# A change to a kernel

A Trainium2 kernel in raw Bass. Each change is traced through the code before it is run; then its result is given, and at the end why.

## The inputs

From the reference program:

~~~python
kernel_name = 'mk_cond_seq_d1_seqx_r4_b5667f'
_drawn_inputs = setup_inputs
def setup_inputs(seed: int=0):
    np.random.seed(seed)
    _w = jnp.asarray
    def _rec_inputs():
        import jax
        import jax.numpy as jnp
        _rk = jax.random.key(seed)
        x = -1.528e-05 + 0.9999 * jax.random.normal(jax.random.fold_in(_rk, 1), (4, 512, 512), jnp.float32)
        _lenS = 512 - jax.random.randint(jax.random.fold_in(_rk, 7), (4,), 0, max(1, 512 // 4) + 1, jnp.int32)
        _lenS2 = 512 - jax.random.randint(jax.random.fold_in(_rk, 8), (4,), 0, max(1, 512 // 4) + 1, jnp.int32)
        itok_B_1_2 = jax.random.randint(jax.random.fold_in(_rk, 11), (4,), 1, 3, jnp.int32)
        return (x, itok_B_1_2)
    x, itok_B_1_2 = _rec_inputs()
    def _L0_cond_setup():
        import jax, jax.numpy as jnp
        import numpy as np
        B, S, H = (8, 512, 512)
        BN = 256
        E = 3
        LN_EPS = 1e-05
        key = jax.random.key(seed)
        ks = jax.random.split(key, 8)
        stream = jax.random.randint(ks[0], (B,), 0, E, dtype=jnp.int32)
        hidden_states = jax.random.normal(ks[1], (B, S, H), dtype=jnp.float32)
        W_down = jax.random.normal(ks[2], (E, H, BN), dtype=jnp.float32) * 0.02
        b_down = jnp.zeros((E, BN), dtype=jnp.float32)
        W_up = jax.random.normal(ks[3], (E, BN, H), dtype=jnp.float32) * 0.02
        b_up = jnp.zeros((E, H), dtype=jnp.float32)
        ln_w = jnp.ones((E, H), dtype=jnp.float32)
        ln_b = jnp.zeros((E, H), dtype=jnp.float32)
        return {'stream': stream, 'hidden_states': hidden_states, 'W_down': W_down, 'b_down': b_down, 'W_up': W_up, 'b_up': b_up, 'ln_w': ln_w, 'ln_b': ln_b}
    _L0_cond_all = _L0_cond_setup()
    _L0_cond_in = {k: v for k, v in _L0_cond_all.items() if k in ('W_down', 'b_down', 'W_up', 'b_up', 'ln_w', 'ln_b')}
    del _L0_cond_all
    return {'x': x, 'itok_B_1_2': itok_B_1_2, 'L0_cond_W_down': _L0_cond_in['W_down'], 'L0_cond_b_down': _L0_cond_in['b_down'], 'L0_cond_W_up': _L0_cond_in['W_up'], 'L0_cond_b_up': _L0_cond_in['b_up'], 'L0_cond_ln_w': _L0_cond_in['ln_w'], 'L0_cond_ln_b': _L0_cond_in['ln_b']}
def setup_inputs(seed=0):
    import zlib
    import numpy as np
    out = dict(_drawn_inputs(seed))
    spreads = {'L0_cond_b_down': (0.0, 0.416),
     'L0_cond_b_up': (0.0, 0.1),
     'L0_cond_ln_w': (1.0, 0.2),
     'L0_cond_ln_b': (0.0, 0.1)}
    factors = {}
    for name, (base, spread) in spreads.items():
        noise = np.random.default_rng([zlib.crc32(name.encode()), seed]).standard_normal(out[name].shape)
        drawn = base * np.exp(spread * noise) if base else spread * noise
        out[name] = jnp.asarray(drawn.astype(out[name].dtype))
    for name, factor in factors.items():
        out[name] = (out[name] * factor).astype(out[name].dtype)
    return out
~~~

## The kernel

This version passes the check below.

~~~python
from contextlib import ExitStack
import concourse.bass as bass
from concourse import mybir
F32 = mybir.dt.float32
F32R = mybir.dt.float32r
ACT = mybir.ActivationFunctionType
ALU = mybir.AluOpType
P = 128
WARM_UP_PRODUCTS = 12
EPS = 1e-5
DMA = 16
BIAS_PAD = 64
def conditional_adapter_kernel(
    nc: bass.Bass,
    x_cols: bass.AP,
    expert_of_batch: bass.AP,
    weights: bass.AP,
    ln_rows: bass.AP,
    out: bass.AP,
):
    B, _, _, HALF, S = x_cols.shape
    KT = 2 * HALF
    H = KT * P
    BN = (weights.shape[2] - BIAS_PAD) // (2 * KT * P) * P
    JT = BN // P
    TT = S // P
    BIAS0 = KT * BN
    WD_END = BIAS0 + 8
    WU0 = BIAS0 + BIAS_PAD
    WROW = WU0 + JT * H
    assert WROW == weights.shape[2] and JT + KT <= 8
    assert (B, KT, JT, TT) == (4, 4, 2, 4) and H <= 512 and S <= 512
    out_rows = out.rearrange("b (p t) h -> b p t h", t=TT)
    LAST = B - 1
    with ExitStack() as ctx:
        def sb(name, shape, dt=F32):
            return ctx.enter_context(nc.sbuf_tensor(name, shape, dt, align_bytes=64))
        def sem(name):
            return ctx.enter_context(nc.semaphore(name))
        x_raw = sb("x_raw", [P, B, KT, S])
        w_raw = sb("w_raw", [P, B, WROW])
        ln_gb = sb("ln_gb", [P, B, 2, H])
        x_res = sb("x_res", [P, 2, KT, S])
        x_hi = sb("x_hi", [P, 2, KT, S], F32R)
        x_lo = sb("x_lo", [P, 2, KT, S], F32R)
        wd_hi = sb("wd_hi", [P, 2, KT, BN], F32R)
        wd_lo = sb("wd_lo", [P, 2, KT, BN], F32R)
        wu_hi = sb("wu_hi", [P, 2, JT, H], F32R)
        wu_lo = sb("wu_lo", [P, 2, JT, H], F32R)
        hid_hi = sb("hid_hi", [P, 2, JT, S], F32R)
        hid_lo = sb("hid_lo", [P, 2, JT, S], F32R)
        result = sb("result", [P, 2, TT, H])
        stats = sb("stats", [P, 2, TT, 6])
        mean_var = sb("mean_var", [P, 2, TT, 2])
        var_eps = sb("var_eps", [P, 2, TT])
        rstd = sb("rstd", [P, 2, TT])
        minus_half = sb("minus_half", [P, TT])
        ident = sb("ident", [P, P])
        hid_ps = ctx.enter_context(nc.psum_tensor("hid_ps", [P, 2, JT, S], F32))
        y_ps = ctx.enter_context(nc.psum_tensor("y_ps", [P, TT, H], F32))
        def raw_wd(b, k0, k1):
            return w_raw[:, b, k0 * BN:k1 * BN].rearrange("q (k n) -> q k n", n=BN)
        def raw_wu(b, j0, j1):
            return w_raw[:, b, WU0 + j0 * H:WU0 + j1 * H].rearrange("q (j n) -> q j n", n=H)
        def bias_down(b, j):
            return w_raw[:, b, BIAS0 + j:BIAS0 + j + 1]
        def bias_up(b, k):
            return w_raw[:, b, BIAS0 + JT + k:BIAS0 + JT + k + 1]
        x_in = [[sem(f"x_in{b}{c}") for c in range(2)] for b in range(B)]
        first_wd_in = [sem(f"first_wd_in{c}") for c in range(2)]
        wd_in = [first_wd_in[1]] + [sem(f"wd_in{b}") for b in range(1, B)]
        wu_in = [sem(f"wu_in{b}") for b in range(B)]
        ln_in = [sem(f"ln_in{b}") for b in range(B)]
        stored = [[sem(f"stored{b}{c}") for c in range(2)] for b in range(LAST)]
        stored_last = [sem(f"stored_last{t}") for t in range(TT)]
        ident_zero = sem("ident_zero")
        ident_done = sem("ident_done")
        half_done = sem("half_done")
        first_wd_lo_done = sem("first_wd_lo_done")
        wd_lo_done = sem("wd_lo_done")
        wu_lo_done = sem("wu_lo_done")
        x_lo_done = sem("x_lo_done")
        rstd_done = sem("rstd_done")
        shifted = sem("shifted")
        first_wd_hi_done = sem("first_wd_hi_done")
        wd_hi_done = sem("wd_hi_done")
        wu_hi_done = sem("wu_hi_done")
        x_hi_done = sem("x_hi_done")
        x_res_done = sem("x_res_done")
        hid_hi_done = sem("hid_hi_done")
        hid_done = sem("hid_done")
        scaled = sem("scaled")
        early_x_hi_done = sem("early_x_hi_done")
        early_x_lo_done = sem("early_x_lo_done")
        hid_lo_done = sem("hid_lo_done")
        stats_done = sem("stats_done")
        mean_done = sem("mean_done")
        var_done = sem("var_done")
        centred = sem("centred")
        norm_done = sem("norm_done")
        last_norm_done = sem("last_norm_done")
        hid_ps_done = sem("hid_ps_done")
        res_placed = sem("res_placed")
        y_done = sem("y_done")
        EARLY = KT + HALF
        def psum_of_half(half):
            return LAST % 2 if half == 0 else 1 - LAST % 2
        def half_tokens(half):
            return slice(half * S // 2, (half + 1) * S // 2)
        SHARED_T = 1
        LAST_ON_DVE = [t for t in range(TT) if t != SHARED_T]
        block = ctx.enter_context(nc.Block())
        @block.sync
        def _(sp):
            expert = [sp.value_load(expert_of_batch[0:1, 0:1], min_val=0, max_val=weights.shape[0] - 1)]
            def row_of(b):
                return weights[bass.ds(expert[b], 1), :, :].rearrange("e q n -> (e q) n")
            def load_x(b, c):
                ks = slice(HALF * c, HALF * (c + 1))
                sp.dma_start(x_raw[:, b, ks, :], x_cols[b, c]).then_inc(x_in[b][c], DMA)
            def load_wd(b):
                sp.dma_start(w_raw[:, b, 0:WD_END], row_of(b)[:, 0:WD_END]).then_inc(wd_in[b], DMA)
            def load_wu(b):
                sp.dma_start(w_raw[:, b, WU0:WROW], row_of(b)[:, WU0:WROW]).then_inc(wu_in[b], DMA)
            def load_ln(b):
                sp.dma_start(ln_gb[:, b, :, :].rearrange("q a h -> q (a h)"),
                             ln_rows[bass.ds(expert[b], 1), :].to_broadcast([P, 2 * H])).then_inc(ln_in[b], DMA)
            def store(b):
                for c in range(2):
                    ts = slice(2 * c, 2 * c + 2)
                    sp.wait_ge(norm_done, TT * b + 2 * c + 2)
                    sp.dma_start(out_rows[b, :, ts, :], result[:, b % 2, ts, :]).then_inc(stored[b][c], DMA)
            sp.dma_start(w_raw[:, 0, 0:HALF * BN], row_of(0)[:, 0:HALF * BN]).then_inc(first_wd_in[0], DMA)
            sp.dma_start(w_raw[:, 0, HALF * BN:WD_END], row_of(0)[:, HALF * BN:WD_END]).then_inc(first_wd_in[1], DMA)
            load_wu(0)
            load_x(1, 0)
            load_x(1, 1)
            _, others = nc.values_load_multi_w_load_instructions(
                expert_of_batch[0:1, 1:B], engines=(mybir.EngineType.SP,), min_val=0, max_val=weights.shape[0] - 1)
            expert.extend(others)
            for b in range(1, B):
                if b > 1:
                    load_x(b, 0)
                    load_x(b, 1)
                load_wd(b)
                load_wu(b)
                load_ln(b - 1)
            load_ln(LAST)
            for b in range(LAST):
                store(b)
            for t in range(TT):
                if t == SHARED_T:
                    sp.wait_ge(shifted, 1)
                else:
                    sp.wait_ge(last_norm_done, LAST_ON_DVE.index(t) + 1)
                sp.dma_start(out_rows[LAST, :, t, :], result[:, LAST % 2, t, :]).then_inc(stored_last[t], DMA)
            for b in range(LAST):
                for c in range(2):
                    sp.wait_ge(stored[b][c], DMA)
            for t in range(TT):
                sp.wait_ge(stored_last[t], DMA)
        @block.gpsimd
        def _(pool):
            def lo_x(b, k):
                pool.wait_ge(x_hi_done, 2 * (b - 1) + k // HALF)
                nc.gpsimd.tensor_tensor(x_lo[:, b % 2, k, :], x_raw[:, b, k, :], x_hi[:, b % 2, k, :].bitcast(F32),
                                        ALU.subtract).then_inc(x_lo_done, 1)
            def lo_wd(b, c):
                pool.wait_ge(wd_hi_done, b)
                p, k0, k1 = b % 2, HALF * c, HALF * (c + 1)
                nc.gpsimd.tensor_tensor(wd_lo[:, p, k0:k1, :], raw_wd(b, k0, k1), wd_hi[:, p, k0:k1, :].bitcast(F32),
                                        ALU.subtract).then_inc(wd_lo_done, 1)
            def lo_wu(b, j):
                pool.wait_ge(wu_hi_done, b + 1)
                nc.gpsimd.tensor_tensor(wu_lo[:, b % 2, j, :], raw_wu(b, j, j + 1)[:, 0, :],
                                        wu_hi[:, b % 2, j, :].bitcast(F32), ALU.subtract).then_inc(wu_lo_done, 1)
            def inverse_std(b, t0, t1):
                pool.wait_ge(var_done, TT * b + t1)
                nc.gpsimd.tensor_tensor(rstd[:, b % 2, t0:t1], var_eps[:, b % 2, t0:t1], minus_half[:, t0:t1],
                                        ALU.pow).then_inc(rstd_done, t1 - t0)
            nc.gpsimd.memset(ident[:], 0.0).then_inc(ident_zero, 1)
            nc.gpsimd.memset(minus_half[:], -0.5).then_inc(half_done, 1)
            pool.wait_ge(ident_zero, 1)
            nc.gpsimd.affine_select(out=ident[:], in_=ident[:], compare_op=ALU.not_equal, fill=1.0, base=0,
                                    pattern=[[-1, P]], channel_multiplier=1).then_inc(ident_done, 1)
            pool.wait_ge(half_done, 1)
            pool.wait_ge(first_wd_hi_done, 1)
            nc.gpsimd.tensor_tensor(wd_lo[:, 0, :, P:BN], raw_wd(0, 0, KT)[:, :, P:BN],
                                    wd_hi[:, 0, :, P:BN].bitcast(F32), ALU.subtract).then_inc(first_wd_lo_done, 1)
            for b in range(B):
                for j in range(JT):
                    lo_wu(b, j)
                if b < LAST:
                    if b:
                        lo_x(b + 1, 0)
                        lo_x(b + 1, 1)
                    if b:
                        lo_wd(b + 1, 0)
                    lo_x(b + 1, 2)
                    lo_x(b + 1, 3)
                    if not b:
                        lo_wd(b + 1, 0)
                    lo_wd(b + 1, 1)
                    inverse_std(b, 0, 2)
                    inverse_std(b, 2, TT)
            for t in range(3):
                inverse_std(LAST, t, t + 1)
            pool.wait_ge(scaled, 1)
            nc.gpsimd.tensor_tensor(result[:, LAST % 2, SHARED_T, :], result[:, LAST % 2, SHARED_T, :],
                                    ln_gb[:, LAST, 1, :], ALU.add).then_inc(shifted, 1)
            inverse_std(LAST, 3, TT)
        @block.scalar
        def _(act):
            def hi_x(b, c):
                p, ks = b % 2, slice(HALF * c, HALF * (c + 1))
                act.wait_ge(x_in[b][c], DMA)
                if b >= 2 and c == 0:
                    act.wait_ge(hid_ps_done, JT * (b - 1))
                nc.scalar.activation(x_hi[:, p, ks, :], x_raw[:, b, ks, :], ACT.Copy).then_inc(x_hi_done, 1)
            def hi_wd(b):
                act.wait_ge(wd_in[b], DMA)
                nc.scalar.activation(wd_hi[:, b % 2, :, :], raw_wd(b, 0, KT), ACT.Copy).then_inc(wd_hi_done, 1)
            def hi_wu(b):
                act.wait_ge(wu_in[b], DMA)
                if b >= 2:
                    act.wait_ge(y_done, TT * (b - 1))
                nc.scalar.activation(wu_hi[:, b % 2, :, :], raw_wu(b, 0, JT), ACT.Copy).then_inc(wu_hi_done, 1)
            def residual(b):
                act.wait_ge(wd_in[b], DMA)
                if b >= 2:
                    act.wait_ge(res_placed, TT * (b - 1))
                for k in range(KT):
                    act.wait_ge(x_in[b][k // HALF], DMA)
                    nc.scalar.activation(x_res[:, b % 2, k, :], x_raw[:, b, k, :], ACT.Identity,
                                         bias=bias_up(b, k)).then_inc(x_res_done, 1)
            def gelu(b, j):
                p = b % 2
                act.wait_ge(hid_ps_done, JT * b + j + 1)
                nc.scalar.activation(hid_hi[:, p, j, :], hid_ps[:, p, j, :], ACT.Gelu,
                                     bias=bias_down(b, j)).then_inc(hid_hi_done, 1)
                nc.scalar.activation(hid_ps[:, p, j, :], hid_ps[:, p, j, :], ACT.Gelu,
                                     bias=bias_down(b, j)).then_inc(hid_done, 1)
            def gelu_half(half, j):
                p, q, tokens = LAST % 2, psum_of_half(half), half_tokens(half)
                act.wait_ge(hid_ps_done, JT * (LAST + half) + j + 1)
                nc.scalar.activation(hid_hi[:, p, j, tokens], hid_ps[:, q, j, 0:S // 2], ACT.Gelu,
                                     bias=bias_down(LAST, j)).then_inc(hid_hi_done, 1)
                nc.scalar.activation(hid_ps[:, q, j, 0:S // 2], hid_ps[:, q, j, 0:S // 2], ACT.Gelu,
                                     bias=bias_down(LAST, j)).then_inc(hid_done, 1)
            for c in range(2):
                act.dma_start(x_raw[:, 0, HALF * c:HALF * (c + 1), :], x_cols[0, c]).then_inc(x_in[0][c], DMA)
            nc.scalar.preload_act_table(ACT.Gelu)
            for c in range(2):
                act.wait_ge(first_wd_in[c], DMA)
            nc.scalar.activation(wd_hi[:, 0, :, P:BN], raw_wd(0, 0, KT)[:, :, P:BN],
                                 ACT.Copy).then_inc(first_wd_hi_done, 1)
            residual(0)
            hi_wu(0)
            gelu(0, 0)
            gelu(0, 1)
            hi_x(1, 1)
            hi_wd(1)
            for b in range(1, B):
                hi_wu(b)
                residual(b)
                if b < LAST:
                    hi_x(b + 1, 0)
                    hi_wd(b + 1)
                    gelu(b, 0)
                    gelu(b, 1)
                    hi_x(b + 1, 1)
            for half in range(2):
                for j in range(JT):
                    gelu_half(half, j)
            act.wait_ge(rstd_done, TT * LAST + SHARED_T + 1)
            act.wait_ge(centred, TT * LAST + SHARED_T + 1)
            nc.scalar.activation(result[:, LAST % 2, SHARED_T, :], y_ps[:, SHARED_T, :], ACT.Copy,
                                 scale=rstd[:, LAST % 2, SHARED_T:SHARED_T + 1]).then_inc(scaled, 1)
        @block.vector
        def _(dve):
            def split_x(b, k):
                p, n = b % 2, KT * b + k + 1
                dve.wait_ge(x_in[b][k // HALF], DMA)
                nc.vector.tensor_copy(x_hi[:, p, k, :], x_raw[:, b, k, :]).then_inc(early_x_hi_done, 1)
                dve.wait_ge(early_x_hi_done, n)
                nc.vector.tensor_tensor(x_lo[:, p, k, :], x_raw[:, b, k, :], x_hi[:, p, k, :].bitcast(F32),
                                        ALU.subtract).then_inc(early_x_lo_done, 1)
            def lo_hidden(b, j):
                p = b % 2
                dve.wait_ge(hid_done, JT * b + j + 1)
                nc.vector.tensor_tensor(hid_lo[:, p, j, :], hid_ps[:, p, j, :], hid_hi[:, p, j, :].bitcast(F32),
                                        ALU.subtract).then_inc(hid_lo_done, 1)
            def lo_hidden_half(half, j):
                p, q, tokens = LAST % 2, psum_of_half(half), half_tokens(half)
                dve.wait_ge(hid_done, JT * (LAST + half) + j + 1)
                nc.vector.tensor_tensor(hid_lo[:, p, j, tokens], hid_ps[:, q, j, 0:S // 2],
                                        hid_hi[:, p, j, tokens].bitcast(F32), ALU.subtract).then_inc(hid_lo_done, 1)
            def tile_stats(b, t):
                dve.wait_ge(y_done, TT * b + t + 1)
                nc.vector.bn_stats(stats[:, b % 2, t, :], y_ps[:, t, :]).then_inc(stats_done, 1)
            def moments(b, t):
                dve.wait_ge(stats_done, TT * b + t + 1)
                nc.vector.bn_aggr(mean_var[:, b % 2, t, :], stats[:, b % 2, t, :]).then_inc(mean_done, 1)
            def shift_var(b, t0, t1):
                dve.wait_ge(mean_done, TT * b + t1)
                nc.vector.tensor_scalar(var_eps[:, b % 2, t0:t1], mean_var[:, b % 2, t0:t1, 1], EPS, None,
                                        ALU.add).then_inc(var_done, t1 - t0)
            def centre(b, t):
                p = b % 2
                dve.wait_ge(mean_done, TT * b + t + 1)
                if t == 0:
                    dve.wait_ge(ln_in[b], DMA)
                nc.vector.scalar_tensor_tensor(out=y_ps[:, t, :], in0=y_ps[:, t, :], scalar=mean_var[:, p, t, 0:1],
                                               in1=ln_gb[:, b, 0, :], op0=ALU.subtract,
                                               op1=ALU.mult).then_inc(centred, 1)
            def finish(b, t):
                p, n = b % 2, TT * b + t + 1
                dve.wait_ge(rstd_done, n)
                dve.wait_ge(centred, n)
                if b >= 2:
                    dve.wait_ge(stored[b - 2][t // 2], DMA)
                nc.vector.scalar_tensor_tensor(out=result[:, p, t, :], in0=y_ps[:, t, :], scalar=rstd[:, p, t:t + 1],
                                               in1=ln_gb[:, b, 1, :], op0=ALU.mult, op1=ALU.add).then_inc(
                                                   last_norm_done if b == LAST else norm_done, 1)
            for k in range(KT):
                split_x(0, k)
            split_x(1, 0)
            for j in range(JT):
                lo_hidden(0, j)
            split_x(1, 1)
            for b in range(LAST):
                for t in range(0, TT, 2):
                    tile_stats(b, t)
                    tile_stats(b, t + 1)
                    moments(b, t)
                    moments(b, t + 1)
                    shift_var(b, t, t + 2)
                    centre(b, t)
                    centre(b, t + 1)
                if b + 1 < LAST:
                    finish(b, 0)
                    finish(b, 1)
                    lo_hidden(b + 1, 0)
                    finish(b, 2)
                    finish(b, 3)
                    lo_hidden(b + 1, 1)
                else:
                    finish(b, 0)
                    lo_hidden_half(0, 0)
                    finish(b, 1)
                    lo_hidden_half(0, 1)
                    finish(b, 2)
                    lo_hidden_half(1, 0)
                    finish(b, 3)
            for t in range(TT):
                tile_stats(LAST, t)
                moments(LAST, t)
                shift_var(LAST, t, t + 1)
                centre(LAST, t)
                if t in LAST_ON_DVE:
                    finish(LAST, t)
                if t == 0:
                    lo_hidden_half(1, 1)
        @block.tensor
        def _(pe):
            def warm_up():
                pe.wait_ge(ident_done, 1)
                for _ in range(WARM_UP_PRODUCTS):
                    nc.tensor.matmul(y_ps[:, 0, 0:P], ident[:], ident[:], start=True, stop=True)
            def down_whole(j):
                for k in range(KT):
                    if k % HALF == 0:
                        pe.wait_ge(x_in[0][k // HALF], DMA)
                        pe.wait_ge(first_wd_in[k // HALF], DMA)
                    last = nc.tensor.matmul(hid_ps[:, 0, j, :], raw_wd(0, k, k + 1)[:, 0, j * P:(j + 1) * P],
                                            x_raw[:, 0, k, :], start=(k == 0), stop=(k == KT - 1))
                last.then_inc(hid_ps_done, 1)
            def x_hi_ready(b, k):
                if KT * b + k < EARLY:
                    pe.wait_ge(early_x_hi_done, KT * b + k + 1)
                else:
                    pe.wait_ge(x_hi_done, 2 * (b - 1) + k // HALF)
            def x_lo_ready(b, k):
                if KT * b + k < EARLY:
                    pe.wait_ge(early_x_lo_done, KT * b + k + 1)
                else:
                    pe.wait_ge(x_lo_done, KT * (b - 1) + k + 1 - HALF)
            def wd_hi_ready(b):
                if b == 0:
                    pe.wait_ge(first_wd_hi_done, 1)
                else:
                    pe.wait_ge(wd_hi_done, b)
            def wd_lo_ready(b, k):
                if b == 0:
                    pe.wait_ge(first_wd_lo_done, 1)
                else:
                    pe.wait_ge(wd_lo_done, 2 * (b - 1) + k // HALF + 1)
            def down(b, j, first):
                p = b % 2
                cols = slice(j * P, (j + 1) * P)
                for k in range(KT):
                    if first:
                        wd_hi_ready(b)
                        x_hi_ready(b, k)
                    nc.tensor.matmul(hid_ps[:, p, j, :], wd_hi[:, p, k, cols], x_hi[:, p, k, :],
                                     start=(k == 0), stop=False)
                    if first:
                        x_lo_ready(b, k)
                    nc.tensor.matmul(hid_ps[:, p, j, :], wd_hi[:, p, k, cols], x_lo[:, p, k, :],
                                     start=False, stop=False)
                    if first:
                        wd_lo_ready(b, k)
                    last = nc.tensor.matmul(hid_ps[:, p, j, :], wd_lo[:, p, k, cols], x_hi[:, p, k, :],
                                            start=False, stop=(k == KT - 1))
                last.then_inc(hid_ps_done, 1)
            def down_half(half, j):
                b, p, q = LAST, LAST % 2, psum_of_half(half)
                cols = slice(j * P, (j + 1) * P)
                tokens = half_tokens(half)
                for k in range(KT):
                    if (half, j) == (0, 0):
                        wd_hi_ready(b)
                        x_hi_ready(b, k)
                    nc.tensor.matmul(hid_ps[:, q, j, 0:S // 2], wd_hi[:, p, k, cols], x_hi[:, p, k, tokens],
                                     start=(k == 0), stop=False)
                    if (half, j) == (0, 0):
                        x_lo_ready(b, k)
                    nc.tensor.matmul(hid_ps[:, q, j, 0:S // 2], wd_hi[:, p, k, cols], x_lo[:, p, k, tokens],
                                     start=False, stop=False)
                    if (half, j) == (0, 0):
                        wd_lo_ready(b, k)
                    last = nc.tensor.matmul(hid_ps[:, q, j, 0:S // 2], wd_lo[:, p, k, cols], x_hi[:, p, k, tokens],
                                            start=False, stop=(k == KT - 1))
                last.then_inc(hid_ps_done, 1)
            def place_residual(b, t):
                pe.wait_ge(x_res_done, KT * (b + 1))
                if b:
                    pe.wait_ge(norm_done, TT * (b - 1) + t + 1)
                for k in range(KT):
                    last = nc.tensor.matmul(y_ps[:, t, k * P:(k + 1) * P], x_res[:, b % 2, k, t * P:(t + 1) * P],
                                            ident[:], start=(k == 0), stop=False, is_transpose=True,
                                            skip_group_check=True)
                last.then_inc(res_placed, 1)
            def up(b, t, j):
                p = b % 2
                rows = slice(t * P, (t + 1) * P)
                n = JT * b + j + 1
                if b == LAST and t >= 2:
                    n += JT
                if t == 0 or (t == 2 and b == LAST):
                    pe.wait_ge(hid_hi_done, n)
                    pe.wait_ge(wu_hi_done, b + 1)
                    pe.wait_ge(wu_lo_done, JT * b + j + 1)
                nc.tensor.matmul(y_ps[:, t, :], hid_hi[:, p, j, rows], wu_hi[:, p, j, :],
                                 start=False, stop=False, skip_group_check=True)
                nc.tensor.matmul(y_ps[:, t, :], hid_hi[:, p, j, rows], wu_lo[:, p, j, :],
                                 start=False, stop=False, skip_group_check=True)
                if t == 0 or (t == 2 and b == LAST):
                    pe.wait_ge(hid_lo_done, n)
                last = nc.tensor.matmul(y_ps[:, t, :], hid_lo[:, p, j, rows], wu_hi[:, p, j, :],
                                        start=False, stop=(j == JT - 1), skip_group_check=True)
                if j == JT - 1:
                    last.then_inc(y_done, 1)
            warm_up()
            for b in range(LAST):
                if b == 0:
                    down_whole(0)
                else:
                    down(b, 0, True)
                down(b, 1, b == 0)
                for t in range(TT if b == 0 else 2):
                    place_residual(b, t)
                for t, j in [(0, 0), (1, 0), (0, 1), (1, 1)]:
                    up(b, t, j)
                for t in range(2, TT):
                    if b:
                        place_residual(b, t)
                    for j in range(JT):
                        up(b, t, j)
            down_half(0, 0)
            down_half(0, 1)
            down_half(1, 0)
            place_residual(LAST, 0)
            place_residual(LAST, 1)
            up(LAST, 0, 0)
            up(LAST, 0, 1)
            down_half(1, 1)
            up(LAST, 1, 0)
            up(LAST, 1, 1)
            for t in range(2, TT):
                place_residual(LAST, t)
                for j in range(JT):
                    up(LAST, t, j)
def kernel(x, itok_B_1_2, L0_cond_W_down, L0_cond_b_down, L0_cond_W_up, L0_cond_b_up, L0_cond_ln_w, L0_cond_ln_b):
    import numpy as np
    import concourse.bacc as bacc
    from concourse.bass_utils import run_bass_kernel_spmd
    x = np.asarray(x)
    B, S, H = x.shape
    E, _, BN = L0_cond_W_down.shape
    kt, jt, tt = H // P, BN // P, S // P
    by_partition = lambda a, n: np.asarray(a).reshape(E, n, P, -1).transpose(0, 2, 1, 3).reshape(E, P, -1)
    biases = np.concatenate([by_partition(L0_cond_b_down, jt), by_partition(L0_cond_b_up, kt)], axis=2)
    arrays = {
        "x_cols": np.ascontiguousarray(
            x.reshape(B, P, tt, 2, kt // 2, P).transpose(0, 3, 5, 4, 2, 1).reshape(B, 2, P, kt // 2, S)),
        "expert_of_batch": np.ascontiguousarray(np.asarray(itok_B_1_2).reshape(1, B)),
        "weights": np.concatenate([by_partition(L0_cond_W_down, kt),
                                   np.pad(biases, ((0, 0), (0, 0), (0, BIAS_PAD - jt - kt))),
                                   by_partition(L0_cond_W_up, jt)], axis=2),
        "ln_rows": np.concatenate([np.asarray(L0_cond_ln_w), np.asarray(L0_cond_ln_b)], axis=1),
    }
    nc = bacc.Bacc("TRN2", target_bir_lowering=False, num_devices=1)
    ins = [nc.dram_tensor(name, a.shape, mybir.dt.from_np(a.dtype), kind="ExternalInput").ap()
           for name, a in arrays.items()]
    out = nc.dram_tensor("out", (B, S, H), F32, kind="ExternalOutput").ap()
    conditional_adapter_kernel(nc, *ins, out)
    r = run_bass_kernel_spmd(nc, [arrays], core_ids=[0])
    return r.results[0]["out"]
~~~

## The check

Each version is built for the chip and then run in the instruction-level simulator with its race detector on. The run must end, and the outputs must be finite and agree with the reference within bounds. A version can fail by a data race, a semaphore race, a deadlock, NaN or inf, wrong values, a read of memory that it has not written, or a refusal by the build. The simulator fills memory that was never written with NaN and refuses most reads of bytes that still belong to an earlier tile. The race detector takes semaphore waits and drains, with what follows from them, as order. Queue order serves between TensorE's matmuls and transposes, except in the row-tile case below; on another engine it does not order a compute instruction's write after an earlier compute instruction's read, whatever the distance. It also counts as data races, when nothing orders them, two engines on one PSUM bank and 32-partition quadrant, reads included; two matmuls from different row tiles of one tiling mode into one bank and quadrant; and two Pool instructions in which different Q7 cores both read or both write the same 16 partitions, the cores being counted from each operand's start partition. A wait on an engine's compute instruction covers its earlier compute instructions. Most reads of SBUF or PSUM bytes last written under another tensor's name are refused, padding included.

## Change 1, to the kernel above

~~~diff
--- before.py
+++ after.py
@@ -108,7 +108,10 @@
         def half_tokens(half):
             return slice(half * S // 2, (half + 1) * S // 2)
         SHARED_T = 1
-        LAST_ON_DVE = [t for t in range(TT) if t != SHARED_T]
+        SPLIT_T = 2
+        DVE_COLS = slice(0, H // 2)
+        ACT_COLS = slice(H // 2, H)
+        LAST_ON_DVE = [0, 2, 3]
         block = ctx.enter_context(nc.Block())
         @block.sync
         def _(sp):
@@ -153,6 +156,8 @@
                     sp.wait_ge(shifted, 1)
                 else:
                     sp.wait_ge(last_norm_done, LAST_ON_DVE.index(t) + 1)
+                    if t == SPLIT_T:
+                        sp.wait_ge(shifted, 2)
                 sp.dma_start(out_rows[LAST, :, t, :], result[:, LAST % 2, t, :]).then_inc(stored_last[t], DMA)
             for b in range(LAST):
                 for c in range(2):
@@ -203,12 +208,16 @@
                     lo_wd(b + 1, 1)
                     inverse_std(b, 0, 2)
                     inverse_std(b, 2, TT)
-            for t in range(3):
-                inverse_std(LAST, t, t + 1)
+            inverse_std(LAST, 0, 1)
+            inverse_std(LAST, 1, 2)
             pool.wait_ge(scaled, 1)
             nc.gpsimd.tensor_tensor(result[:, LAST % 2, SHARED_T, :], result[:, LAST % 2, SHARED_T, :],
                                     ln_gb[:, LAST, 1, :], ALU.add).then_inc(shifted, 1)
+            inverse_std(LAST, 2, 3)
             inverse_std(LAST, 3, TT)
+            pool.wait_ge(scaled, 2)
+            nc.gpsimd.tensor_tensor(result[:, LAST % 2, SPLIT_T, ACT_COLS], result[:, LAST % 2, SPLIT_T, ACT_COLS],
+                                    ln_gb[:, LAST, 1, ACT_COLS], ALU.add).then_inc(shifted, 1)
         @block.scalar
         def _(act):
             def hi_x(b, c):
@@ -276,6 +285,11 @@
             act.wait_ge(centred, TT * LAST + SHARED_T + 1)
             nc.scalar.activation(result[:, LAST % 2, SHARED_T, :], y_ps[:, SHARED_T, :], ACT.Copy,
                                  scale=rstd[:, LAST % 2, SHARED_T:SHARED_T + 1]).then_inc(scaled, 1)
+            act.wait_ge(rstd_done, TT * LAST + SPLIT_T + 1)
+            act.wait_ge(centred, TT * LAST + SPLIT_T + 1)
+            act.wait_ge(stored[LAST - 2][SPLIT_T // 2], DMA)
+            nc.scalar.activation(result[:, LAST % 2, SPLIT_T, ACT_COLS], y_ps[:, SPLIT_T, ACT_COLS], ACT.Copy,
+                                 scale=rstd[:, LAST % 2, SPLIT_T:SPLIT_T + 1]).then_inc(scaled, 1)
         @block.vector
         def _(dve):
             def split_x(b, k):
@@ -313,14 +327,14 @@
                 nc.vector.scalar_tensor_tensor(out=y_ps[:, t, :], in0=y_ps[:, t, :], scalar=mean_var[:, p, t, 0:1],
                                                in1=ln_gb[:, b, 0, :], op0=ALU.subtract,
                                                op1=ALU.mult).then_inc(centred, 1)
-            def finish(b, t):
+            def finish(b, t, cols=slice(0, H)):
                 p, n = b % 2, TT * b + t + 1
                 dve.wait_ge(rstd_done, n)
                 dve.wait_ge(centred, n)
                 if b >= 2:
                     dve.wait_ge(stored[b - 2][t // 2], DMA)
-                nc.vector.scalar_tensor_tensor(out=result[:, p, t, :], in0=y_ps[:, t, :], scalar=rstd[:, p, t:t + 1],
-                                               in1=ln_gb[:, b, 1, :], op0=ALU.mult, op1=ALU.add).then_inc(
+                nc.vector.scalar_tensor_tensor(out=result[:, p, t, cols], in0=y_ps[:, t, cols],
+                                               scalar=rstd[:, p, t:t + 1], in1=ln_gb[:, b, 1, cols], op0=ALU.mult, op1=ALU.add).then_inc(
                                                    last_norm_done if b == LAST else norm_done, 1)
             for k in range(KT):
                 split_x(0, k)
@@ -356,8 +370,10 @@
                 tile_stats(LAST, t)
                 moments(LAST, t)
                 shift_var(LAST, t, t + 1)
+                if t == TT - 1:
+                    finish(LAST, SPLIT_T, DVE_COLS)
                 centre(LAST, t)
-                if t in LAST_ON_DVE:
+                if t == 0 or t == TT - 1:
                     finish(LAST, t)
                 if t == 0:
                     lo_hidden_half(1, 1)
~~~

### Trace

1. The diff, hunk by hunk.
- Constants: adds `SPLIT_T = 2`, `DVE_COLS` = columns 0:256, `ACT_COLS` = columns 256:512; `LAST_ON_DVE` is written out as [0, 2, 3].
- Sync: the store of last tile t=2 also waits `shifted >= 2`.
- Pool: `inverse_std(LAST, 2, 3)` moves behind the first shift; a second add on `result[:, 1, 2, 256:512]` follows, waiting `scaled >= 2` and incrementing `shifted`.
- Scalar: a new Copy reads `y_ps[:, 2, 256:512]` and `rstd[:, 1, 2:3]`, writes `result[:, 1, 2, 256:512]`, and waits on `rstd_done`, `centred` and `stored[1][1]`.
- Vector: `finish` takes `cols`.
- Vector tail: `finish(3, 2, DVE_COLS)` is issued in trip t=3 before `centre(3, 3)`; the full `finish` runs for t=0 and t=3 only.

2. Layout. With H = S = 512 in fp32, one row is 2048 bytes. The Trainium skill's page "PSUM — Partial Sum Buffer" gives 8 banks of 2 KiB per partition. `hid_ps` is [128, 2, 2, 512], four banks; `y_ps` is [128, 4, 512], four banks. All eight are used, so `y_ps[:, t, :]` is exactly one bank. Both column halves of `y_ps[:, 2, :]` lie in one bank and span all four quadrants. No allocation changes.

3. Counts for LAST = 3, TT = 4. After batches 0 to 2, `var_done`, `rstd_done` and `centred` each stand at 12.
- Vector t=0: `var_done` 13, `centred` 13, `finish(3,0)` waits `rstd_done >= 13`, `last_norm_done` 1.
- t=1: `var_done` 14, `centred` 14, no finish.
- t=2: `var_done` 15, `centred` 15, no finish.
- t=3: `var_done` 16, `finish(3,2,DVE_COLS)` waits `rstd_done >= 15`, `centred >= 15`, `stored[1][1]`, giving `last_norm_done` 2; `centred` 16; `finish(3,3)` waits 16 and 16, giving 3.
Sync waits `LAST_ON_DVE.index(t) + 1`: 1, 2, 3 for t = 0, 2, 3. These match the order of increments, all from Vector.

4. Does moving `inverse_std(LAST, 2, 3)` behind `pool.wait_ge(scaled, 1)` close a cycle? Pool now runs: rstd 13 (needs `var_done` 13), rstd 14 (needs 14), wait `scaled` 1, shift, rstd 15, rstd 16, wait `scaled` 2, shift. `scaled` 1 needs `rstd_done >= 14`, `centred >= 14` and the earlier `gelu_half` calls. Vector reaches `centre(3,1)` needing only rstd 13, `hid_done` for `lo_hidden_half(1,1)` and `y_done` 14. TensorE's `up(3,1,*)` needs nothing from the tail of Pool. So `scaled` 1 arrives, then rstd 15 after `var_done` 15, which Vector posts without waiting on rstd 15. `scaled` 2 needs rstd 15, `centred` 15 and `stored[1][1]`; `store(1)` waits only `norm_done` 6 and 8. `place_residual(3, 3)` waits `norm_done` 12, posted before the tail. Every wait has its producer ahead of it, and no cycle forms.

5. Semaphore sources. `scaled` is incremented only by Scalar (1, then 2), `shifted` only by Pool (1, then 2), `rstd_done` only by Pool in the order 13, 14, 15, 16. Each new wait value names one increment. `stored[1][1]` carries one DMA and is waited at the full 16, so that wait is unambiguous too.

6. Writes to `result[:, 1, 2, :]`. The previous content is batch 1, read by the store with `ts = 2:4`, semaphore `stored[1][1]`. Vector waits `stored[b - 2][t // 2]` = `stored[1][1]`; Scalar waits `stored[LAST - 2][SPLIT_T // 2]`, the same one. Vector writes columns 0:256 and Scalar 256:512, which are disjoint SBUF bytes. Pool's add follows `scaled >= 2`. The store waits `last_norm_done >= 2` and `shifted >= 2`, which covers both halves.

7. Operands and values. Scalar reads PSUM fp32 and writes SBUF fp32, with a [128,1] SBUF scale written by the Pool instruction that posts rstd 15. Pool's add touches SBUF only, all operands from partition 0, so each Q7 core keeps its own 16 partitions. Its read of `ln_gb[:, 3, 1, 256:512]` is ordered through `scaled` 2, `centred` 15, and Vector's `dve.wait_ge(ln_in[b], DMA)` in `centre(3, 0)`. The arithmetic is centred × rstd + ln_b on both halves, the same formula as `finish`. Vector's op keeps one PSUM tensor input.

8. Scalar's first tail Copy reads bank `y_ps[:, 1, :]` after `centred >= 14`, Vector's last access to it. Vector then works on t=2 and t=3, and TensorE writes banks t=2 and t=3. That bank has one user at a time.

9. Is bank `y_ps[:, 2, :]` held by one engine at a time? The accesses are TensorE writes up to `y_done` 15, then Vector `bn_stats` and `centre(3,2)` up to `centred` 15, then two readers:
- Scalar: `nc.scalar.activation(result[:, LAST % 2, SPLIT_T, ACT_COLS], y_ps[:, SPLIT_T, ACT_COLS], ACT.Copy, ...)`
- Vector: `finish(LAST, SPLIT_T, DVE_COLS)`, with `in0=y_ps[:, t, cols]`.
Both come after TensorE and after `centre(3,2)` by `centred >= 15`. What remains is their order against each other.

10. Is Vector's read after Scalar's? Vector waits `rstd_done >= 15`, `centred >= 15` and `stored[1][1]`. Rstd 15 is posted by Pool after `pool.wait_ge(scaled, 1)`, which covers the first Copy only. `pool.wait_ge(scaled, 2)` stands after both remaining `inverse_std` calls, so even rstd 16 does not carry it. Vector's earlier waits on Scalar (`hid_done` up to 10) name instructions before the tail Copies. Nothing puts the second Copy first.

11. Is Scalar's read after Vector's? `centred >= 15` is met by `centre(3,2)`, which precedes the split `finish` in Vector's stream; 16 would be needed to cover it. `rstd_done >= 15` follows `var_done >= 15`, also earlier than that `finish`. `stored[1][1]` follows `norm_done` 8. Scalar never waits on `last_norm_done`. The two reads are therefore unordered in both directions, and both can be released by the same increment, rstd 15.

12. Do disjoint columns or read-only access excuse the pair? The check counts two engines on one PSUM bank and quadrant as a data race, reads included. The Trainium skill's page "PSUM — Partial Sum Buffer" states the same: a ScalarE read with a VectorE read collides even at disjoint columns of a bank. Columns 0:256 and 256:512 are bytes 0 to 1023 and 1024 to 2047 of one bank, on all four quadrants. The pair is a bank conflict.

13. Bank `y_ps[:, 3, :]` is touched in the tail by TensorE and then by Vector alone, ordered by `y_done` 16.

14. Weighing. The build meets legal operands and unchanged space, the waits all resolve, and the values are right on paper. The one fault is the unordered Scalar and Vector reads of bank `y_ps[:, 2, :]`, which lack an ordering edge on every schedule. The forecast is a data race reported as a PSUM bank conflict in the last batch's tile 2.

Verdict before the run: it fails with a data race (chance of passing: 3 in 100).

### Result

The version failed with a data race.

~~~text
PsumBankConflict: PSUM bank conflict (core 0): DVE READ(y_ps) and the earlier Activation READ(y_ps) both use PSUM bank 6, partitions 0-31, and nothing orders them: the earlier instruction is Activation instruction #53 and engine DVE is only synchronized with Activation instructions through #52.
Prior Instruction I-390 : ACT Activation wait:S[stored11]>=16 out=[dt.float32@result_set+3328:[[4096, 128], [1, 256]]] in=[dt.float32@y_ps_set+1280:[[2048, 128], [1, 256]], 0, dt.float32@rstd_set+6:[[8, 128], [1, 1]], 0] func=ActivationFunctionType.Copy  update:S[scaled]++1
Current Instruction I-602 : DVE TensorScalarPtr wait:S[stored11]>=16 out=[dt.float32@result_set+3072:[[4096, 128], [1, 256]]] in=[dt.float32@y_ps_set+1024:[[2048, 128], [1, 256]], dt.float32@rstd_set+6:[[8, 128], [1, 1]], dt.float32@ln_gb_set+3584:[[4096, 128], [1, 256]]] op0=AluOpType.mult reverse0=False op1=AluOpType.add reverse1=False apply_transpose=False is_tensor_scalar_addr=False is_scalar_tensor_tensor=True is_tensor_tensor_scan=False negate_second_output=False  update:S[last_norm_done]++1
~~~

## Trying a fix

Steps 9 to 12 found this fault: I-390 is the second Scalar Copy, I-602 is finish(LAST, SPLIT_T, DVE_COLS), and bank 6 is y_ps[:, 2, :]. The split finish needs a wait for scaled 2, which names the missing Activation #53.

~~~diff
--- before.py
+++ after.py
@@ -372,4 +372,5 @@
                 shift_var(LAST, t, t + 1)
                 if t == TT - 1:
+                    dve.wait_ge(scaled, 2)
                     finish(LAST, SPLIT_T, DVE_COLS)
                 centre(LAST, t)
~~~

Scaled 2 is posted by the second Copy, so Vector's read of bank 6 now follows it. The Copy needs rstd_done 15, centred 15 and stored[1][1]. Vector posts var_done 15 and centred 15 in trip 2, and Pool's rstd 15 needs only scaled 1 besides, so no cycle forms. Both increments of scaled are counted. No other tail bank has two unordered users. A hidden second fault is the remaining, small risk. Chance of passing: 95 in 100.

The patched version passed the check.

The run confirms that the `scaled` 2 wait orders the bank 6 readers, and that no cycle or second fault shows in the simulator; the patched version was not run on a chip. The patch cures the fault. It gives up the overlap of the two halves and also holds `centre(3, 3)`, on another bank, behind the Copy. Placing the wait and split `finish` after that `centre` would free it; no run tested that.

## Why change 1 failed

The rule: two engines on one PSUM bank and 32-partition quadrant must be ordered, reads and disjoint columns included. The check applies it, and the Trainium skill's page "PSUM — Partial Sum Buffer" agrees. In the original kernel Vector alone finished tile 2, and of `y_ps` Scalar read only tile 1's bank, after `centred >= 14`.

A chip would be harmed whenever the reads overlap: that page reports error status 1004 and wrong read data for this pairing on trn2. This kernel on a chip: not run.

The trace in hindsight. Steps 9 to 12 decided it: they named both readers, showed no order in either direction, and rejected disjoint columns as an excuse.

Step 4 has one false phrase: Vector reaches `centre(3,1)` "needing only rstd 13, `hid_done` ... and `y_done` 14". It also waits `ln_in[3] >= 16` in `centre(3, 0)` and `stored[1][0] >= 16` in `finish(3, 0)`. Both come from Sync DMAs that need nothing from the tail, so the no-cycle finding stands.

Step 2 inferred the bank layout from the sizes; the message's bank 6 confirms it. "Through #52" fits step 10. The patched version keeps the Pool reorder, the split writes and the store waits, which supports steps 4 to 7 in the simulator.

To carry over. When a change splits a PSUM tile's columns between ScalarE and VectorE, work out the bank and quadrants of each part. If they share a bank and quadrant, find a wait, direct or through other engines, that covers one reader's completion before the other starts, since a common upstream wait orders neither.
